# A change to a kernel

A Trainium2 kernel in Tile for eight cores. Each change is traced through the code before it is run; then its result is given, and at the end why.

## The inputs

From the reference program:

~~~python
kernel_name = 'mk_conv_preact_d1_conv_nchw64_f793cb'
~~~

The reference program's inputs, by name, type and shape, before any split over the cores:

~~~text
x: bfloat16 [8, 64, 224, 224]
L0_conv_W_id: bfloat16 [64, 64, 3, 3]
L0_conv_b_id: bfloat16 [64]
L0_conv_W_dl: bfloat16 [64, 64]
L0_conv_b_dl: bfloat16 [64]
L0_conv_W_al: bfloat16 [64, 64]
L0_conv_b_al: bfloat16 [64]
L0_conv_W1_low: bfloat16 [4, 64]
L0_conv_W2_low: bfloat16 [64, 4]
L0_conv_W_dh: bfloat16 [192, 192]
L0_conv_b_dh: bfloat16 [192]
L0_conv_W_ah: bfloat16 [192, 192]
L0_conv_b_ah: bfloat16 [192]
L0_conv_W1_high: bfloat16 [12, 192]
L0_conv_W2_high: bfloat16 [192, 12]
L0_conv_W_enc: bfloat16 [64, 256, 3, 3]
L0_conv_b_enc: bfloat16 [64]
~~~

## The kernel

This version passes the check below.

~~~python
import numpy as np
import ml_dtypes
import concourse.bass as bass
import concourse.tile as tile
from concourse import mybir
from concourse.libnrt import (
    PhysicalAddress,
    get_dma_mask_from_physical,
    logical_to_physical_core_id,
)
BF = mybir.dt.bfloat16
F32 = mybir.dt.float32
ALU = mybir.AluOpType
ACTF = mybir.ActivationFunctionType
AX = mybir.AxisListType
NC = 8
H = W = 224
C = 64
RS = H // NC
HALF = RS // 2
NK = HALF // 2
GN_N = 2 * H * W
EPS = 1e-5
DEC_LO = [-0.07576571478927333, -0.02963552764599851, 0.49761866763201545, 0.8037387518059161, 0.29785779560527736, -0.09921954357684722, -0.012603967262037833, 0.0322231006040427]
DEC_HI = [-0.0322231006040427, -0.012603967262037833, 0.09921954357684722, 0.29785779560527736, -0.8037387518059161, 0.49761866763201545, 0.02963552764599851, -0.07576571478927333]
MX = [0, 0, 6, 0, 0, 1, 1, 4, 5, 1, 3, 0, 0, 0, 3, 2]
MY = [0, 1, 0, 5, 2, 0, 2, 0, 0, 6, 0, 4, 6, 3, 5, 2]
def input_shard_spec():
    return {}
def _dilate(f, d):
    g = np.zeros((len(f) - 1) * d + 1)
    g[::d] = f
    return g
def _tables():
    base = np.convolve(_dilate(DEC_LO, 1), _dilate(DEC_LO, 2))
    gL = np.convolve(base, _dilate(DEC_LO, 4))
    gH = np.convolve(base, _dilate(DEC_HI, 4))
    n = H
    circ = {}
    for name, g in (("L", gL), ("H", gH)):
        m = np.zeros((n, n))
        for k, v in enumerate(g):
            m[np.arange(n), (np.arange(n) + k) % n] += v
        circ[name] = m
    def basis(u):
        b = np.cos(np.pi * u * (np.arange(n) + 0.5) / n) / np.sqrt(n)
        return b * np.sqrt(2.0) if u != 0 else b
    bs = np.stack([basis(u * 32) for u in range(7)], axis=1)
    proj = np.concatenate([circ["L"].T @ bs, circ["H"].T @ bs], axis=1)
    f = np.zeros((NC, 80, 2, 2, 74))
    for r in range(NC):
        for q in range(40):
            for par in range(2):
                rel = 2 * q + par if q < 39 else -2 + par
                for g in range(2):
                    dst = f[r, 40 * g + q, par, g]
                    for rho in range(30):
                        k = rel + 1 - rho
                        row = RS * r - 1 + rho
                        if 0 <= k < len(gL) and 0 <= row < H:
                            dst[2 * rho] = gL[k]
                            dst[2 * rho + 1] = gH[k]
                    if 0 <= rel < RS:
                        dst[60:74] = proj[RS * r + rel]
    ind = np.zeros((NC, 10, 4, W))
    for r in range(NC):
        for t, row in enumerate((RS * r, RS * r + 5, RS * r + 5, RS * r + RS - 1)):
            for dy in range(3):
                for dx in range(3):
                    for w in range(W):
                        ind[r, dy * 3 + dx, t, w] = 0 <= row + dy - 1 < H and 0 <= w + dx - 1 < W
            ind[r, 9, t, :] = 1
    hm = np.ones((NC, 128, 2))
    hm[0, :, 0] = 0
    hm[NC - 1, :, 1] = 0
    wf = np.zeros((112, 2, 462))
    for h in range(2):
        rows = slice(112 * h, 112 * h + 112)
        wf[:, h, 0:224] = circ["L"].T[rows]
        wf[:, h, 224:448] = circ["H"].T[rows]
        wf[:, h, 448:462] = proj[rows]
    psum = proj.sum(axis=0)
    d8 = (np.outer(psum, psum) / NC).reshape(2, 7, 2, 7).transpose(0, 2, 1, 3).reshape(196)
    dsum = np.array([bs[:, MX[g]].sum() * bs[:, MY[g]].sum() for g in range(16)])
    mask = np.zeros((49, 256))
    cf = np.zeros((128, 420))
    for o in range(256):
        g = o // 4 if o < 64 else (o - 64) // 12
        mask[MX[g] * 7 + MY[g], o] = 1
        if o < 64:
            cf[o, 384] = dsum[g]
        else:
            cf[(o - 64) % 96, 385 + (o - 64) // 96] = dsum[g]
    cf[:, 0:128] = np.kron(np.eye(64), np.ones((2, 2))) / GN_N
    for i in range(2):
        for c in range(64):
            for j in range(2):
                cf[i * 64 + c, 128 + 128 * i + j * 64 + c] = 1
    cf[:, 387] = 1.0
    gains = {"L": gL.sum(), "H": gH.sum()}
    for half, hh in enumerate("LH"):
        for kt, ww in enumerate("LH"):
            cf[64 * half : 64 * half + 64, 388 + kt] = -gains[hh] * gains[ww]
    for p in range(9):
        cf[p, 390 + p] = 1.0
    for p in range(128):
        cf[p, 400 + p % 2] = 1.0
        cf[p, 402 + p % 4] = 1.0
    cg = np.zeros((64, 452))
    cg[:, 0:196] = d8[None, :]
    cg[0:49, 196:452] = mask
    bf = ml_dtypes.bfloat16
    return dict(
        pf=f.reshape(NC, 80, 296).astype(bf),
        pi=ind.reshape(NC, 10, 896).astype(bf),
        hm=hm.astype(np.float32),
        wf=wf.reshape(112, 924).astype(bf),
        cf=cf.astype(np.float32),
        cg=cg.astype(np.float32),
        cb=np.eye(128).astype(bf),
    )
def kernel(tc, ins, outs):
    nc = tc.nc
    P = {k.replace("L0_conv_", ""): v for k, v in ins.items()}
    x = ins["x"]
    out = outs[0]
    T = _tables()
    dram = {k: nc.inline_tensor(v, name="tab_" + k) for k, v in T.items()}
    groups = [list(range(NC))]
    PE = nc.tensor
    V = nc.vector
    S = nc.scalar
    G = nc.gpsimd
    ET = mybir.EngineType
    from contextlib import ExitStack
    with ExitStack() as es:
        es.enter_context(tc.manual_schedule(engines={ET.PE, ET.Activation, ET.DVE, ET.SP}))
        cp = es.enter_context(tc.sbuf_pool(name="cp", bufs=1))
        pA = es.enter_context(tc.psum_pool(name="pA", bufs=2))
        pB = es.enter_context(tc.psum_pool(name="pB", bufs=2))
        pC = es.enter_context(tc.psum_pool(name="pC", bufs=2))
        pid = nc.sync.partition_id()
        X = [cp.tile([128, 30, W], BF, name=f"X{p}") for p in range(4)]
        S1 = cp.tile([112, 2, 74, 64], BF, name="S1")
        bands = cp.tile([128, 30, 2, W], BF, name="bands")
        E = cp.tile([128, NK, 448], BF, name="E")
        cfT = cp.tile([128, 420], F32, name="cfT")
        cgT = cp.tile([64, 452], F32, name="cgT")
        cbT = cp.tile([128, 128], BF, name="cbT")
        pfT = cp.tile([80, 296], BF, name="pfT")
        indT = cp.tile([128, 4, W], BF, name="indT")
        hmT = cp.tile([128, 2], F32, name="hmT")
        wfT = cp.tile([112, 924], BF, name="wfT")
        junk = cp.tile([128, 8, W], BF, name="junk")
        x0s = ExitStack()
        x0p = x0s.enter_context(tc.sbuf_pool(name="x0p", bufs=1))
        x0 = x0p.tile([80, 32, 2, W], BF, name="x0")
        WidN = x0p.tile([64, 576], BF, name="WidN")
        WencN = x0p.tile([64, 2304], BF, name="WencN")
        WalN = cp.tile([64, 64], BF, name="WalN")
        WahN = x0p.tile([96, 2, 192], BF, name="WahN")
        WdlN = cp.tile([64, 64], BF, name="WdlN")
        WdhN = x0p.tile([96, 2, 192], BF, name="WdhN")
        W1lN = cp.tile([4, 64], BF, name="W1lN")
        W1hN = cp.tile([12, 192], BF, name="W1hN")
        W2lN = cp.tile([64, 4], BF, name="W2lN")
        W2hN = cp.tile([96, 2, 12], BF, name="W2hN")
        bvec = cp.tile([128, 8], BF, name="bvec")
        Bt = cp.tile([128, 64], BF, name="Bt")
        wz = cp.tile([128, 512], BF, name="wz")
        V.memset(wz[:], 0.0)
        V.memset(Bt[:], 0.0)
        V.memset(bvec[:], 0.0)
        V.memset(indT[:], 0.0)
        ident = cbT
        S.dma_start(out=cbT[:], in_=dram["cb"][:, :])
        S.dma_start(out=WencN[:], in_=P["W_enc"][:, :, :, :].rearrange("o c a b -> o (c a b)"))
        S.dma_start(out=WidN[:], in_=P["W_id"][:, :, :, :].rearrange("o c a b -> o (c a b)"))
        S.dma_start(out=WdlN[:], in_=P["W_dl"][:, :])
        S.dma_start(out=WdhN[:], in_=P["W_dh"][:, :].rearrange("(k p) c -> p k c", k=2))
        WencR = x0p.tile([64, 9, 256], BF, name="WencR")
        WidR = x0p.tile([64, 9, 64], BF, name="WidR")
        G.tensor_copy(WencR[:], WencN[:].rearrange("p (c t) -> p t c", t=9))
        G.tensor_copy(WidR[:], WidN[:].rearrange("p (c t) -> p t c", t=9))
        xv = x[:, :, :, :].rearrange("b c (r q two) w -> b r q c two w", r=NC, two=2)
        xr = x[:, :, :, :].rearrange("b c (r h) w -> b c r h w", r=NC)
        nb1 = (pid + 1) % NC
        nb2 = (pid + 2) % NC
        nb7 = (pid + 7) % NC
        def load_rows(p, a, b):
            nc.sync.dma_start(
                out=X[p][:, 1 + a : 1 + b, :],
                in_=xr[2 * p : 2 * p + 2, :, bass.ds(pid, 1), a:b].rearrange("b c o h w -> (b c) (o h) w"),
            )
        def load_halo(p):
            nc.sync.dma_start(
                out=X[p][:, 0:1, :],
                in_=xr[2 * p : 2 * p + 2, :, bass.ds(nb7, 1), 27:28].rearrange("b c o h w -> (b c) (o h) w"),
            )
            nc.sync.dma_start(
                out=X[p][:, 29:30, :],
                in_=xr[2 * p : 2 * p + 2, :, bass.ds(nb1, 1), 0:1].rearrange("b c o h w -> (b c) (o h) w"),
            )
        def load_x0(blk, lo, n, q0, c0, c1, eng=nc.sync):
            for g in range(2):
                eng.dma_start(
                    out=x0[40 * g + lo : 40 * g + lo + n, c0:c1, :, :],
                    in_=xv[0, bass.ds(blk, 1), q0 : q0 + n, 32 * g + c0 : 32 * g + c1].rearrange("o q c t w -> (o q) c t w"),
                )
        load_rows(0, 0, 14)
        load_rows(0, 14, 28)
        nc.sync.dma_start(out=pfT[0:80, :], in_=dram["pf"][bass.ds(pid, 1), :, :].rearrange("o p e -> (o p) e"))
        load_x0(nb7, 39, 1, 13, 0, 32)
        for c0, c1 in ((0, 9), (9, 21), (21, 32)):
            load_x0(pid, 0, 14, 0, c0, c1)
            load_x0(nb1, 14, 14, 0, c0, c1)
            load_x0(nb2, 28, 11, 0, c0, c1)
            if c0 == 0:
                nc.sync.dma_start(out=cfT[:], in_=dram["cf"][:, :])
        nc.sync.dma_start(out=wfT[:], in_=dram["wf"][:, :])
        nc.sync.dma_start(out=cgT[:], in_=dram["cg"][:, :])
        nc.sync.dma_start(out=hmT[:], in_=dram["hm"][bass.ds(pid, 1), :, :].rearrange("o p e -> (o p) e"))
        load_halo(0)
        nc.sync.dma_start(out=WalN[:], in_=P["W_al"][:, :])
        nc.sync.dma_start(out=WahN[:], in_=P["W_ah"][:, :].rearrange("(k p) c -> p k c", k=2))
        nc.sync.dma_start(out=indT[0:10], in_=dram["pi"][bass.ds(pid, 1), :, :].rearrange("o p (a b) -> (o p) a b", a=4))
        def load_pair(p):
            load_rows(p, 0, 14)
            load_rows(p, 14, 28)
            load_halo(p)
        load_pair(1)
        G.dma_start(out=W1lN[:], in_=P["W1_low"][:, :])
        G.dma_start(out=W1hN[:], in_=P["W1_high"][:, :])
        G.dma_start(out=W2lN[:], in_=P["W2_low"][:, :])
        G.dma_start(out=W2hN[:], in_=P["W2_high"][:, :].rearrange("(k p) c -> p k c", k=2))
        col = lambda nm, a, b: P[nm][a:b].rearrange("(p one) -> p one", one=1)
        G.dma_start(out=bvec[0:64, 1:2], in_=col("b_dl", 0, 64))
        G.dma_start(out=bvec[0:96, 2:3], in_=col("b_dh", 0, 96))
        G.dma_start(out=bvec[0:96, 3:4], in_=col("b_dh", 96, 192))
        G.dma_start(out=bvec[0:64, 0:1], in_=col("b_id", 0, 64))
        G.dma_start(out=bvec[64:128, 0:1], in_=col("b_id", 0, 64))
        G.dma_start(out=bvec[0:64, 4:5], in_=col("b_al", 0, 64))
        G.dma_start(out=bvec[0:96, 5:6], in_=col("b_ah", 0, 96))
        G.dma_start(out=bvec[0:96, 6:7], in_=col("b_ah", 96, 192))
        G.dma_start(out=Bt[9:10, :], in_=P["b_enc"][:].rearrange("(one p) -> one p", one=1))
        Gm = cfT[:, 0:128]
        Rm = [cfT[:, 128:256], cfT[:, 256:384]]
        DCOL = cfT[0:96, 384:387]
        ONE = cfT[:, 387:388]
        NGAIN = cfT[:, 388:390]
        I9 = cfT[0:9, 390:399]
        SEL2 = cfT[:, 400:402]
        SEL4 = cfT[:, 402:406]
        D8 = cgT[:, 0:196]
        MASK = cgT[0:49, 196:452]
        def warm(n):
            for _ in range(n):
                ps = pA.tile([128, 512], F32, name="psWm", tag="a")
                PE.matmul(ps[:], wz[:, 0:128], wz[:], start=True, stop=True)
        W1T = cp.tile([96, 3, 12], BF, name="W1T")
        W2T = cp.tile([12, 3, 96], BF, name="W2T")
        WdT = cp.tile([64, 4, 192], BF, name="WdT")
        Wt = cp.tile([128, 9, 64], BF, name="Wt")
        WencT = x0p.tile([96, 3, 9, 64], BF, name="WencT")
        id2 = cp.tile([128, 64], BF, name="id2")
        bv = cp.tile([128, 8], F32, name="bv")
        bdD = cp.tile([96, 3], F32, name="bdD")
        V.memset(W1T[:], 0.0)
        V.memset(W2T[:], 0.0)
        V.memset(WencT[64:96, 0], 0.0)
        spl = ((0, 5), (5, 9))
        banks = [(pA, "a"), (pA, "a"), (pB, "b0"), (pB, "b1"), (pC, "c"), (pC, "c"), (pB, "b0"), (pB, "b1")]
        rot = [0]
        def bank(name):
            pool, tag = banks[rot[0] % 8]
            rot[0] += 1
            return pool.tile([128, 8, 64], F32, name=name, tag=tag)
        def id_transposes(s):
            t0, t1 = spl[s]
            ps = bank("psW")
            for t in range(t0, t1):
                for hh in range(2):
                    PE.matmul(ps[64 * hh : 64 * hh + 64, t - t0, :], WidR[:, t, :], ident[0:64, 0:64], start=True, stop=True)
            S.copy(Wt[:, t0:t1], ps[:, 0 : t1 - t0, :])
        def enc_transposes(blk, s):
            k0, kn = ((0, 64), (64, 96), (160, 96))[blk]
            t0, t1 = spl[s]
            ps = bank("psE")
            for t in range(t0, t1):
                PE.matmul(ps[0:kn, t - t0, :], WencR[:, t, k0 : k0 + kn], ident[0:64, 0:64], start=True, stop=True)
            S.copy(WencT[0:kn, blk, t0:t1], ps[0:kn, 0 : t1 - t0, :])
        def wd_transposes():
            ps = pA.tile([128, 512], F32, name="psM", tag="a")
            PE.matmul(ps[0:64, 0:64], WdlN[:], ident[0:64, 0:64], start=True, stop=True)
            for k in range(2):
                PE.matmul(ps[0:64, 192 + 96 * k : 288 + 96 * k], WdhN[:, k, 0::3], ident[0:96, 0:96], start=True, stop=True)
            V.tensor_copy(WdT[:, 0, 0:64], ps[0:64, 0:64])
            V.tensor_copy(WdT[:, 1, :], ps[0:64, 192:384])
            ps = pA.tile([128, 512], F32, name="psM", tag="a")
            for b in range(1, 3):
                for k in range(2):
                    PE.matmul(ps[0:64, 192 * (b - 1) + 96 * k : 192 * (b - 1) + 96 * k + 96], WdhN[:, k, b::3], ident[0:96, 0:96], start=True, stop=True)
            V.tensor_copy(WdT[:, 2:4, :], ps[0:64, 0:384].rearrange("p (a b) -> p a b", a=2))
        def mlp_transposes():
            ps = pA.tile([128, 512], F32, name="psM", tag="a")
            PE.matmul(ps[0:64, 0:4], W1lN[:], ident[0:4, 0:4], start=True, stop=True)
            for k in range(2):
                PE.matmul(ps[0:96, 12 + 12 * k : 24 + 12 * k], W1hN[:, 96 * k : 96 * k + 96], ident[0:12, 0:12], start=True, stop=True)
            PE.matmul(ps[0:4, 64:128], W2lN[:], ident[0:64, 0:64], start=True, stop=True)
            for k in range(2):
                PE.matmul(ps[0:12, 128 + 96 * k : 224 + 96 * k], W2hN[:, k, :], ident[0:96, 0:96], start=True, stop=True)
            V.tensor_copy(W1T[0:64, 0, 0:4], ps[0:64, 0:4])
            V.tensor_copy(W1T[:, 1:3, :], ps[0:96, 12:36].rearrange("p (a b) -> p a b", a=2))
            V.tensor_copy(W2T[0:4, 0, 0:64], ps[0:4, 64:128])
            V.tensor_copy(W2T[:, 1:3, :], ps[0:12, 128:320].rearrange("p (a b) -> p a b", a=2))
        st = cp.tile([128, 4, 2], F32, name="st")
        sa = cp.tile([128, 4, 2], F32, name="sa")
        bn = cp.tile([128, 4, 14, 6], F32, name="bn")
        mv = cp.tile([128, 4, 3], F32, name="mv")
        def stat_v(p, q):
            V.bn_stats(bn[:, p, q], X[p][:, 1 + 2 * q : 3 + 2 * q, :].rearrange("p a b -> p (a b)"))
        def stat_a(p, na):
            src = X[p][:, 29 - na : 29, :]
            S.activation(junk[:, 0:na], src, ACTF.Square, accum_out=sa[:, p, 1:2])
            S.activation(junk[:, 0:na], src, ACTF.Identity, accum_out=sa[:, p, 0:1])
        def stat_end(p, na):
            nd = RS - na
            V.bn_aggr(mv[:, p, 0:2], bn[:, p, 0 : nd // 2])
            V.scalar_tensor_tensor(mv[:, p, 2:3], mv[:, p, 0:1], mv[:, p, 0:1], mv[:, p, 1:2], ALU.mult, ALU.add)
            if na:
                V.scalar_tensor_tensor(st[:, p, 0:1], mv[:, p, 0:1], float(nd * W), sa[:, p, 0:1], ALU.mult, ALU.add)
                V.scalar_tensor_tensor(st[:, p, 1:2], mv[:, p, 2:3], float(nd * W), sa[:, p, 1:2], ALU.mult, ALU.add)
            else:
                V.tensor_scalar(st[:, p, :], mv[:, p, 0:3:2], float(nd * W), None, ALU.mult)
        def allgather(dst, src):
            with tc.collective(replica_groups=groups, sems=1, shared_outs=[dst]) as cc:
                inc = cc.remote_dma_broadcast_einops(dst, src, remote_sem=cc.sems[0], repeat="R v e -> S (R v) e")
                cc.wait_inc(cc.sems[0], inc, acquire=[dst])
        def exchange(p0, n):
            nv = 2 * n
            ps = pC.tile([128, 512], F32, name="psX", tag="c")
            PE.matmul(ps[0:nv, 0:128], st[:, p0 : p0 + n, :].rearrange("p a b -> p (a b)"), Gm, start=True, stop=True)
            mine = cp.tile([nv, 128], F32, name=f"mine{p0}")
            V.tensor_copy(mine[:], ps[0:nv, 0:128])
            every = cp.tile([8 * nv, 128], F32, name=f"every{p0}")
            allgather(every[:], mine[:])
            return every
        mean = cp.tile([128, 5], F32, name="mean")
        rstd = cp.tile([128, 5], F32, name="rstd")
        sdv = cp.tile([128, 5], F32, name="sdv")
        shift = cp.tile([128, 5], F32, name="shift")
        cbias = cp.tile([128, 2, 4], F32, name="cbias")
        Wc = cp.tile([128, 4, 64], BF, name="Wc")
        edge = cp.tile([128, 4, 4], F32, name="edge")
        dummy = cp.tile([1, 1], F32, name="dummy")
        oneb = cp.tile([128, 1], BF, name="oneb")
        def affine(ps, cols, n, after=None):
            src = ps[:, 0 : 2 * n].rearrange("p (a b) -> p a b", b=2)
            sc = cp.tile([128, 2, n], F32, name=f"sc{cols.start}")
            dm = mean[:, cols]
            V.tensor_copy(dm, src[:, :, 0])
            V.tensor_tensor(sc[:, 0], dm, dm, ALU.mult)
            V.tensor_tensor(sc[:, 1], src[:, :, 1], sc[:, 0], ALU.subtract)
            V.tensor_scalar(sc[:, 1], sc[:, 1], 0.0, EPS, ALU.max, ALU.add)
            S.activation(sdv[:, cols], sc[:, 1], ACTF.Sqrt)
            if after:
                after()
            V.reciprocal(rstd[:, cols], sdv[:, cols])
            V.scalar_tensor_tensor(shift[:, cols], dm, -1.0, rstd[:, cols], ALU.mult, ALU.mult)
        def fold(p0, n):
            sl = slice(p0, p0 + n)
            ps2 = pC.tile([128, 512], F32, name="psR2", tag="c")
            for i in range(2):
                PE.matmul(ps2[:, 4 * i : 4 * i + n], Rm[i], mean[:, sl], start=True, stop=True)
            V.tensor_scalar(cbias[:, :, sl], ps2[:, 0:8].rearrange("p (a b) -> p a b", a=2)[:, :, 0:n], bv[:, 0:1], None, ALU.add)
            for p in range(p0, p0 + n):
                V.scalar_tensor_tensor(Wc[:, p, :], id2[:], sdv[:, p : p + 1], Wt[:, 4, :], ALU.mult, ALU.add)
        def norm_halo(p):
            for e in range(2):
                V.tensor_tensor(edge[:, p, 2 * e : 2 * e + 1], rstd[:, p : p + 1], hmT[:, e : e + 1], ALU.mult)
                V.tensor_tensor(edge[:, p, 2 * e + 1 : 2 * e + 2], shift[:, p : p + 1], hmT[:, e : e + 1], ALU.mult)
                row = 29 * e
                V.tensor_scalar(X[p][:, row, :], X[p][:, row, :], edge[:, p, 2 * e : 2 * e + 1], edge[:, p, 2 * e + 1 : 2 * e + 2], ALU.mult, ALU.add)
        def norm(p, a, b):
            V.tensor_scalar(X[p][:, a:b, :], X[p][:, a:b, :], rstd[:, p : p + 1], shift[:, p : p + 1], ALU.mult, ALU.add)
        fv = pfT[:].rearrange("p (a b) -> p a b", a=2)
        S1e = [S1[:, h].rearrange("p k (g c) -> p c g k", g=2) for h in range(2)]
        ev = [0]
        def step1(c0, n):
            for h in range(2):
                ps = pB.tile([128, 512], F32, name="ps1", tag=f"b{ev[0] % 2}")
                for ci in range(n):
                    for par in range(2):
                        PE.matmul(
                            ps[0:112, 148 * ci : 148 * ci + 148],
                            x0[:, c0 + ci, par, 112 * h : 112 * h + 112],
                            fv[:, par, :],
                            start=par == 0,
                            stop=par == 1,
                        )
                eng = S.copy if ev[0] % 2 else V.tensor_copy
                eng(S1e[h][:, c0 : c0 + n], ps[0:112, 0 : 148 * n].rearrange("p (c g k) -> p c g k", g=2, k=74))
                ev[0] += 1
        bsh = cp.tile([128, 2, 3], F32, name="bsh")
        scl = cp.tile([128, 3], F32, name="scl")
        def step2(rho, both=False):
            ps = pC.tile([128, 512], F32, name="ps2", tag="c")
            for h in range(2):
                PE.matmul(ps[:, 0:448], S1[:, h, 2 * rho : 2 * rho + 2, :].rearrange("p a b -> p (a b)"), wfT[:, 462 * h : 462 * h + 448], start=h == 0, stop=h == 1)
            e = 1 if rho == 0 else 2 if rho == 29 else 0
            for kt in range(2):
                src = ps[:, 224 * kt : 224 * kt + 224]
                if both and kt:
                    V.tensor_scalar(bands[:, rho, kt, :], src, scl[:, e : e + 1], bsh[:, kt, e : e + 1], ALU.mult, ALU.add)
                else:
                    S.activation(bands[:, rho, kt, :], src, ACTF.Identity, bias=bsh[:, kt, e : e + 1], scale=scl[:, e : e + 1])
        rng = {0: (slice(1, 224), slice(0, 223)), 1: (slice(0, 224), slice(0, 224)), 2: (slice(0, 223), slice(1, 224))}
        taps = [4, 1, 7, 0, 3, 6, 2, 5, 8]
        Weff = cp.tile([128, 2, 9, 64], BF, name="Weff")
        lk = cp.tile([128, 448], F32, name="lk")
        def enc(k):
            ps = pA.tile([128, 2, W], F32, name="psEn", tag="a")
            for n, (kt, t) in enumerate([(kt, t) for kt in range(2) for t in taps]):
                dy, dx = divmod(t, 3)
                oc, ic = rng[dx]
                for j in range(2):
                    r0 = 14 * j + 2 * k + dy
                    PE.matmul(ps[64 * j : 64 * j + 64, :, oc], Weff[:, kt, t, :], bands[:, r0 : r0 + 2, kt, ic], start=n == 0, stop=False)
            for j in range(2):
                t0 = 0 if (j == 0 and k == 0) else 2 if (j == 1 and k == NK - 1) else 1
                PE.matmul(ps[64 * j : 64 * j + 64], Bt[:], indT[:, t0 : t0 + 2, :], start=False, stop=True)
            pf = ps[:].rearrange("p a b -> p (a b)")
            S.activation(lk[:], pf, ACTF.Copy, scale=0.01)
            V.tensor_tensor(E[:, k, :], pf, lk[:], ALU.max)
        def conv(k, p, pt=None, n0=0, n1=9):
            if pt is None:
                pt = [pB.tile([128, 512], F32, name=f"pt{i}", tag=f"b{i}") for i in range(2)]
            for n, t in list(enumerate(taps))[n0:n1]:
                dy, dx = divmod(t, 3)
                oc, ic = rng[dx]
                for j in range(2):
                    for i in range(2):
                        r0 = 14 * j + 2 * k + dy
                        hs = slice(64 * i, 64 * i + 64)
                        w = Wc[hs, p, :] if t == 4 else Wt[hs, t, :]
                        PE.matmul(
                            pt[i][64 * j : 64 * j + 64, 0:448].rearrange("p (a b) -> p a b", a=2)[:, :, oc],
                            w,
                            X[p][hs, r0 : r0 + 2, ic],
                            start=n == 0,
                            stop=n == 8,
                        )
            return pt
        def evict(k, p, pt, stage, pp):
            for i in range(2):
                V.scalar_tensor_tensor(stage[:, pp, i, :], pt[i][:, 0:448], cbias[:, i, p : p + 1], E[:, k, :], ALU.add, ALU.add)
        S.activation(dummy[:], wz[0:1, 0:1], ACTF.Sqrt)
        warm(13)
        for blk in range(3):
            for sp in range(2):
                enc_transposes(blk, sp)
            warm(1)
        id_transposes(0)
        warm(1)
        id_transposes(1)
        NA = 8
        for q in range(5):
            stat_v(0, q)
        V.tensor_copy(id2[0:64, :], ident[0:64, 0:64])
        V.tensor_copy(id2[64:128, :], ident[64:128, 64:128])
        for q in range(5, 10):
            stat_v(0, q)
        stat_a(0, NA)
        stat_end(0, NA)
        warm(8)
        step1(0, 3)
        warm(1)
        step1(3, 3)
        ev0 = exchange(0, 1)
        warm(1)
        step1(6, 3)
        wd_transposes()
        mlp_transposes()
        warm(1)
        for c0 in (9, 12, 15):
            step1(c0, 3)
            warm(1)
        V.tensor_copy(oneb[:], ONE)
        V.tensor_copy(bv[:], bvec[:])
        V.tensor_tensor(bdD[:], bv[0:96, 1:4], DCOL, ALU.mult)
        psd = pC.tile([128, 512], F32, name="psd", tag="c")
        PE.matmul(psd[:, 0:2], ev0[:], SEL2[0:16, :], start=True, stop=True)
        PE.matmul(psd[0:64, 2:4], ev0[:, 0:64], SEL2[0:16, :], start=True, stop=True)
        PE.matmul(psd[64:128, 2:4], ev0[:, 0:64], SEL2[0:16, :], start=True, stop=True)
        src = psd[:, 0:4].rearrange("p (a b) -> p a b", b=2)
        sc = cp.tile([128, 2, 2], F32, name="sc0")
        c5 = slice(0, 5, 4)
        step1(18, 3)
        V.tensor_copy(mean[:, c5], src[:, :, 0])
        V.tensor_tensor(sc[:, 0], mean[:, c5], mean[:, c5], ALU.mult)
        V.tensor_tensor(sc[:, 1], src[:, :, 1], sc[:, 0], ALU.subtract)
        V.tensor_scalar(sc[:, 1], sc[:, 1], 0.0, EPS, ALU.max, ALU.add)
        S.activation(sdv[:, c5], sc[:, 1], ACTF.Sqrt)
        warm(1)
        step1(21, 3)
        warm(1)
        m0, a0 = mean[:, 4:5], rstd[:, 4:5]
        V.reciprocal(rstd[:, c5], sdv[:, c5])
        WdS = cp.tile([64, 4, 192], BF, name="WdS")
        nm0 = cp.tile([64, 1], F32, name="nm0")
        V.tensor_scalar(nm0[:], mean[0:64, 4:5], -1.0, None, ALU.mult)
        V.tensor_copy(scl[:, 0:1], a0)
        step1(24, 3)
        V.tensor_scalar(WdS[:, 0, 0:64], WdT[:, 0, 0:64], rstd[0:64, 4:5], None, ALU.mult)
        V.tensor_scalar(WdS[:, 1:4, :], WdT[:, 1:4, :], rstd[0:64, 4:5], None, ALU.mult)
        warm(1)
        step1(27, 3)
        for e in range(2):
            V.tensor_tensor(scl[:, 1 + e : 2 + e], a0, hmT[:, e : e + 1], ALU.mult)
        step1(30, 2)
        for kt in range(2):
            V.tensor_scalar(bsh[:, kt, :], scl[:], m0, NGAIN[:, kt : kt + 1], ALU.mult, ALU.mult)
        S.activation(dummy[:], wz[0:1, 0:1], ACTF.Sigmoid)
        V.scalar_tensor_tensor(shift[:, 0:1], mean[:, 0:1], -1.0, rstd[:, 0:1], ALU.mult, ALU.mult)
        norm_halo(0)
        psz = pC.tile([128, 512], F32, name="psz", tag="c")
        psz4 = psz[0:64, 0:196].rearrange("p (h a u v) -> p h a u v", h=2, a=2, u=7)
        for hu in range(2):
            for u in range(7):
                for h in range(2):
                    PE.matmul(
                        psz4[:, hu, :, u, :],
                        S1[:, h, 60 + 7 * hu + u, :],
                        wfT[:, 462 * h + 448 : 462 * h + 462],
                        start=h == 0,
                        stop=h == 1,
                    )
        zg = cp.tile([64, 4, 49], BF, name="zg")
        V.scalar_tensor_tensor(zg[:].rearrange("p a b -> p (a b)"), D8, nm0[:], psz[0:64, 0:196], ALU.mult, ALU.add)
        step2(0)
        psp = pA.tile([128, 512], F32, name="psp", tag="a")
        PE.matmul(psp[0:49, 0:64], zg[:, 0, :], WdS[:, 0, 0:64], start=True, stop=True)
        for b in range(3):
            PE.matmul(psp[0:49, 64:256], zg[:, 1 + b, :], WdS[:, 1 + b, :], start=b == 0, stop=b == 2)
        pm = x0p.tile([49, 256], BF, name="pm")
        V.tensor_tensor(pm[:], psp[0:49, 0:256], MASK, ALU.mult)
        step2(1)
        psy = pA.tile([128, 512], F32, name="psy", tag="a")
        PE.matmul(psy[0:1, 0:256], oneb[0:49, :], pm[:], start=True, stop=True)
        ymine = x0p.tile([1, 256], BF, name="ymine")
        V.tensor_copy(ymine[:], psy[0:1, 0:256])
        yall = cp.tile([8, 256], BF, name="yall")
        allgather(yall[:], ymine[:])
        for rho in (2, 3, 14):
            step2(rho, True)
        step2(15)
        fold(0, 1)
        warm(1)
        psq = pA.tile([128, 512], F32, name="psq", tag="a")
        for k, o0 in enumerate((0, 64, 160)):
            PE.matmul(psq[0:96, k : k + 1], yall[:, o0 : o0 + 96], oneb[0:8, :], start=True, stop=True)
        yv = cp.tile([96, 3], BF, name="yv")
        V.tensor_tensor(yv[:], psq[0:96, 0:3], bdD[:], ALU.add)
        V.memset(X[2][0:1, 1, 0:2], 0.0)
        V.memset(X[2][0:1, 15, 0:2], 0.0)
        load_pair(2)
        load_pair(3)
        warm(1)
        psh = pA.tile([128, 512], F32, name="psh", tag="a")
        PE.matmul(psh[0:12, 0:1], W1T[:, 0, :], yv[:, 0:1], start=True, stop=True)
        for k in range(2):
            PE.matmul(psh[0:12, 1:2], W1T[:, 1 + k, :], yv[:, 1 + k : 2 + k], start=k == 0, stop=k == 1)
        hid = cp.tile([12, 2], BF, name="hid")
        V.tensor_scalar(hid[:], psh[0:12, 0:2], 0.0, None, ALU.max)
        warm(1)
        pss = pA.tile([128, 512], F32, name="pss", tag="a")
        PE.matmul(pss[0:96, 0:1], W2T[:, 0, :], hid[:, 0:1], start=True, stop=True)
        for k in range(2):
            PE.matmul(pss[0:96, 1 + k : 2 + k], W2T[:, 1 + k, :], hid[:, 1:2], start=True, stop=True)
        sg = cp.tile([96, 3], F32, name="sg")
        S.activation(sg[:], pss[0:96, 0:3], ACTF.Sigmoid)
        norm(0, 1, 4)
        norm(0, 14, 18)
        sWl = x0p.tile([64, 64], BF, name="sWl")
        sWh = x0p.tile([96, 2, 192], BF, name="sWh")
        sba = x0p.tile([96, 3, 9], BF, name="sba")
        V.tensor_scalar(sWl[:], WalN[:], sg[0:64, 0:1], None, ALU.mult)
        for k in range(2):
            V.tensor_scalar(sWh[:, k], WahN[:, k], sg[:, 1 + k : 2 + k], None, ALU.mult)
        step2(16, True)
        step2(17, True)
        for blk in range(3):
            S.activation(sba[:, blk], bv[0:96, 4 + blk : 5 + blk].to_broadcast([96, 9]), ACTF.Copy, scale=sg[:, blk : blk + 1])
        for kt in range(2):
            for s, (t0, t1) in enumerate(spl):
                ps = (pC if kt else pA).tile([128, 8, 64], F32, name="psF", tag="c" if kt else "a")
                if kt == 0:
                    PE.matmul(ps[0:64, 0 : t1 - t0, :], sWl[:], WencT[0:64, 0, t0:t1, :], start=True, stop=True)
                    hb = ((64, 1),)
                else:
                    hb = ((0, 0), (64, 2))
                for p0, b in hb:
                    for k in range(2):
                        PE.matmul(ps[p0 : p0 + 64, 0 : t1 - t0, :], sWh[:, k, b::3], WencT[:, 1 + k, t0:t1, :], start=k == 0, stop=k == 1)
                (S.copy if s else V.tensor_copy)(Weff[:, kt, t0:t1], ps[:, 0 : t1 - t0, :])
        b9 = x0p.tile([9, 9, 64], F32, name="b9")
        for t0, t1 in spl:
            ps9 = pB.tile([128, 8, 64], F32, name="ps9", tag="b0" if t0 else "b1")
            for blk in range(3):
                PE.matmul(ps9[0:9, 0 : t1 - t0, :], sba[:, blk, :], WencT[:, blk, t0:t1, :], start=blk == 0, stop=blk == 2)
            V.tensor_tensor(b9[:, t0:t1], ps9[0:9, 0 : t1 - t0, :], I9[:, t0:t1].rearrange("p (a one) -> p a one", one=1).to_broadcast([9, t1 - t0, 64]), ALU.mult)
        with nc.allow_low_precision("bias row"):
            V.tensor_reduce(Bt[0:9, :], b9[:].rearrange("p t o -> p o t"), AX.X, ALU.add)
        pools = {}
        ov = out[:, :, :, :].rearrange("b o (r j k) w -> r j o b (k w)", r=NC, j=2)
        nship = [0]
        def ship(k, b0, n, stage):
            nb = 2 * n
            land = pools["lnd"].tile([128, 7, 4, 448], BF, name="land")
            inc = sum(
                get_dma_mask_from_physical(logical_to_physical_core_id(r, 0), logical_to_physical_core_id(0, 0)).bit_count()
                for r in range(1, NC)
            )
            with tc.collective(
                replica_groups=groups, sems=1, shared_outs=[land[:]], alternate_barrier_sems=True, stream=f"ship{nship[0] % 2}"
            ) as cc:
                nship[0] += 1
                for arm in tc.SwitchCoreId([ET.Pool, ET.SP], n=128):
                    lg = arm.logical
                    r = lg % NC
                    if r == 0:
                        cc.wait_entry_barrier(synchronizes=[land[:]])
                        cc.wait_inc(cc.sems[0], inc, acquire=[land[:]])
                        for rr in range(NC):
                            for j in range(2):
                                src = (
                                    stage[64 * j : 64 * j + 64, 0:n].rearrange("p a b e -> p (a b) e")
                                    if rr == 0
                                    else land[64 * j : 64 * j + 64, rr - 1, 0:nb]
                                )
                                nc.sync.dma_start(
                                    out=ov[rr, j, :, b0 : b0 + nb, 448 * k : 448 * k + 448],
                                    in_=src,
                                )
                    else:
                        tgt = PhysicalAddress.from_phys(logical_to_physical_core_id(lg - r, arm.node_id_4), node_id=arm.node_id_4)
                        mask = get_dma_mask_from_physical(arm.pa.phys, tgt.phys)
                        cc.remote_dma(
                            land[:, r - 1, 0:nb].rearrange("p a e -> p (a e)"),
                            stage[:, 0:n].rearrange("p a b e -> p (a b e)"),
                            remote_sem=cc.sems[0],
                            pid=tgt.pnc,
                            routing_id=tgt.rid,
                            dma_engine_mask=mask,
                        )
        def new_stage():
            return pools["stg"].tile([128, 2, 2, 448], BF, name="stage")
        norm(0, 4, 14)
        norm(0, 18, 29)
        x0s.close()
        pools["stg"] = es.enter_context(tc.sbuf_pool(name="stg", bufs=3))
        pools["lnd"] = es.enter_context(tc.sbuf_pool(name="lnd", bufs=2))
        for q in range(3):
            stat_v(1, q)
        enc(0)
        pt = conv(0, 0)
        stage = new_stage()
        evict(0, 0, pt, stage, 0)
        ship(0, 0, 1, stage)
        S.activation(dummy[:], wz[0:1, 0:1], ACTF.Sqrt)
        for q in range(3, 10):
            stat_v(1, q)
        stat_a(1, NA)
        stat_end(1, NA)
        for rho in (4, 5, 18, 19):
            step2(rho)
        ev1 = exchange(1, 1)
        enc(1)
        psr = pC.tile([128, 512], F32, name="psr", tag="c")
        PE.matmul(psr[:, 0:2], ev1[:], SEL2[0:16, :], start=True, stop=True)
        affine(psr, slice(1, 2), 1)
        fold(1, 1)
        norm_halo(1)
        norm(1, 1, 29)
        pt = conv(0, 1)
        stage = new_stage()
        evict(0, 1, pt, stage, 0)
        ship(0, 2, 1, stage)
        state = dict(enc=1, step2=1)
        def chunk(k, hh, mid=None):
            stage = new_stage()
            for pp in range(2):
                pt = conv(k, 2 * hh + pp)
                evict(k, 2 * hh + pp, pt, stage, pp)
                if pp == 0 and mid:
                    mid()
            ship(k, 4 * hh, 2, stage)
        def nxt(k):
            for rho in (2 * k + 2, 2 * k + 3, 2 * k + 16, 2 * k + 17):
                if rho < 14 or rho > 17:
                    step2(rho)
            enc(k)
        def stats23(p):
            for q in range(10):
                stat_v(p, q)
            stat_a(p, NA)
            stat_end(p, NA)
        chunk(1, 0, lambda: nxt(2))
        stats23(2)
        chunk(2, 0, lambda: nxt(3))
        stats23(3)
        ev2 = exchange(2, 2)
        chunk(3, 0)
        psr = pC.tile([128, 512], F32, name="psr", tag="c")
        PE.matmul(psr[:, 0:4], ev2[:], SEL4[0:32, :], start=True, stop=True)
        affine(psr, slice(2, 4), 2)
        fold(2, 2)
        for p in (2, 3):
            norm_halo(p)
            norm(p, 1, 29)
        chunk(0, 1, lambda: nxt(4))
        chunk(1, 1)
        chunk(4, 0, lambda: nxt(5))
        chunk(2, 1)
        chunk(5, 0, lambda: nxt(6))
        chunk(3, 1)
        chunk(6, 0)
        chunk(4, 1)
        chunk(5, 1)
        chunk(6, 1)
~~~

## The check

Each version is built for the chip and then run in the instruction-level simulator with its race detector on. The run must end, and the outputs must be finite and agree with the reference within bounds. A version can fail by a data race, a semaphore race, a deadlock, NaN or inf, wrong values, a read of memory that it has not written, or a refusal by the build. The simulator fills memory that was never written with NaN and refuses most reads of bytes that still belong to an earlier tile. Tile gives a tile its slot at its first write; tiles of one tag take their slots in the order in which the code first writes them, while other ready work may be reordered; a deadlock over slots is found when the kernel is built.

## Change 1, to the kernel above

~~~diff
--- before.py
+++ after.py
@@ -180,8 +180,6 @@
         S.dma_start(out=WdhN[:], in_=P["W_dh"][:, :].rearrange("(k p) c -> p k c", k=2))
         WencR = x0p.tile([64, 9, 256], BF, name="WencR")
         WidR = x0p.tile([64, 9, 64], BF, name="WidR")
-        G.tensor_copy(WencR[:], WencN[:].rearrange("p (c t) -> p t c", t=9))
-        G.tensor_copy(WidR[:], WidN[:].rearrange("p (c t) -> p t c", t=9))
         xv = x[:, :, :, :].rearrange("b c (r q two) w -> b r q c two w", r=NC, two=2)
         xr = x[:, :, :, :].rearrange("b c (r h) w -> b c r h w", r=NC)
         nb1 = (pid + 1) % NC
@@ -269,6 +267,8 @@
         V.memset(W2T[:], 0.0)
         V.memset(WencT[64:96, 0], 0.0)
         spl = ((0, 5), (5, 9))
+        V.tensor_copy(WencR[:], WencN[:].rearrange("p (c t) -> p t c", t=9))
+        S.copy(WidR[:], WidN[:].rearrange("p (c t) -> p t c", t=9))
         banks = [(pA, "a"), (pA, "a"), (pB, "b0"), (pB, "b1"), (pC, "c"), (pC, "c"), (pB, "b0"), (pB, "b1")]
         rot = [0]
         def bank(name):
@@ -294,13 +294,13 @@
             PE.matmul(ps[0:64, 0:64], WdlN[:], ident[0:64, 0:64], start=True, stop=True)
             for k in range(2):
                 PE.matmul(ps[0:64, 192 + 96 * k : 288 + 96 * k], WdhN[:, k, 0::3], ident[0:96, 0:96], start=True, stop=True)
-            V.tensor_copy(WdT[:, 0, 0:64], ps[0:64, 0:64])
-            V.tensor_copy(WdT[:, 1, :], ps[0:64, 192:384])
+            S.copy(WdT[:, 0, 0:64], ps[0:64, 0:64])
+            S.copy(WdT[:, 1, :], ps[0:64, 192:384])
             ps = pA.tile([128, 512], F32, name="psM", tag="a")
             for b in range(1, 3):
                 for k in range(2):
                     PE.matmul(ps[0:64, 192 * (b - 1) + 96 * k : 192 * (b - 1) + 96 * k + 96], WdhN[:, k, b::3], ident[0:96, 0:96], start=True, stop=True)
-            V.tensor_copy(WdT[:, 2:4, :], ps[0:64, 0:384].rearrange("p (a b) -> p a b", a=2))
+            S.copy(WdT[:, 2:4, :], ps[0:64, 0:384].rearrange("p (a b) -> p a b", a=2))
         def mlp_transposes():
             ps = pA.tile([128, 512], F32, name="psM", tag="a")
             PE.matmul(ps[0:64, 0:4], W1lN[:], ident[0:4, 0:4], start=True, stop=True)
@@ -309,10 +309,8 @@
             PE.matmul(ps[0:4, 64:128], W2lN[:], ident[0:64, 0:64], start=True, stop=True)
             for k in range(2):
                 PE.matmul(ps[0:12, 128 + 96 * k : 224 + 96 * k], W2hN[:, k, :], ident[0:96, 0:96], start=True, stop=True)
-            V.tensor_copy(W1T[0:64, 0, 0:4], ps[0:64, 0:4])
-            V.tensor_copy(W1T[:, 1:3, :], ps[0:96, 12:36].rearrange("p (a b) -> p a b", a=2))
-            V.tensor_copy(W2T[0:4, 0, 0:64], ps[0:4, 64:128])
-            V.tensor_copy(W2T[:, 1:3, :], ps[0:12, 128:320].rearrange("p (a b) -> p a b", a=2))
+            mlp_ps.append(ps)
+        mlp_ps = []
         st = cp.tile([128, 4, 2], F32, name="st")
         sa = cp.tile([128, 4, 2], F32, name="sa")
         bn = cp.tile([128, 4, 14, 6], F32, name="bn")
@@ -404,7 +402,8 @@
         bsh = cp.tile([128, 2, 3], F32, name="bsh")
         scl = cp.tile([128, 3], F32, name="scl")
         def step2(rho, both=False):
-            ps = pC.tile([128, 512], F32, name="ps2", tag="c")
+            pool, tag = (pC, "c") if not both or rho % 2 else (pB, f"b{rho // 2 % 2}")
+            ps = pool.tile([128, 512], F32, name="ps2", tag=tag)
             for h in range(2):
                 PE.matmul(ps[:, 0:448], S1[:, h, 2 * rho : 2 * rho + 2, :].rearrange("p a b -> p (a b)"), wfT[:, 462 * h : 462 * h + 448], start=h == 0, stop=h == 1)
             e = 1 if rho == 0 else 2 if rho == 29 else 0
@@ -461,33 +460,33 @@
                 enc_transposes(blk, sp)
             warm(1)
         id_transposes(0)
+        id_transposes(1)
         warm(1)
-        id_transposes(1)
-        NA = 8
-        for q in range(5):
-            stat_v(0, q)
-        V.tensor_copy(id2[0:64, :], ident[0:64, 0:64])
-        V.tensor_copy(id2[64:128, :], ident[64:128, 64:128])
-        for q in range(5, 10):
+        wd_transposes()
+        warm(2)
+        mlp_transposes()
+        warm(2)
+        NA = 6
+        for q in range(11):
             stat_v(0, q)
         stat_a(0, NA)
         stat_end(0, NA)
-        warm(8)
+        V.tensor_copy(W1T[0:64, 0, 0:4], mlp_ps[0][0:64, 0:4])
+        V.tensor_copy(W1T[:, 1:3, :], mlp_ps[0][0:96, 12:36].rearrange("p (a b) -> p a b", a=2))
+        V.tensor_copy(W2T[0:4, 0, 0:64], mlp_ps[0][0:4, 64:128])
+        V.tensor_copy(W2T[:, 1:3, :], mlp_ps[0][0:12, 128:320].rearrange("p (a b) -> p a b", a=2))
         step1(0, 3)
         warm(1)
         step1(3, 3)
         ev0 = exchange(0, 1)
         warm(1)
-        step1(6, 3)
-        wd_transposes()
-        mlp_transposes()
-        warm(1)
-        for c0 in (9, 12, 15):
-            step1(c0, 3)
-            warm(1)
+        V.tensor_copy(id2[0:64, :], ident[0:64, 0:64])
+        V.tensor_copy(id2[64:128, :], ident[64:128, 64:128])
         V.tensor_copy(oneb[:], ONE)
         V.tensor_copy(bv[:], bvec[:])
         V.tensor_tensor(bdD[:], bv[0:96, 1:4], DCOL, ALU.mult)
+        for c0 in (6, 9, 12, 15, 18):
+            step1(c0, 3)
         psd = pC.tile([128, 512], F32, name="psd", tag="c")
         PE.matmul(psd[:, 0:2], ev0[:], SEL2[0:16, :], start=True, stop=True)
         PE.matmul(psd[0:64, 2:4], ev0[:, 0:64], SEL2[0:16, :], start=True, stop=True)
@@ -495,15 +494,12 @@
         src = psd[:, 0:4].rearrange("p (a b) -> p a b", b=2)
         sc = cp.tile([128, 2, 2], F32, name="sc0")
         c5 = slice(0, 5, 4)
-        step1(18, 3)
         V.tensor_copy(mean[:, c5], src[:, :, 0])
         V.tensor_tensor(sc[:, 0], mean[:, c5], mean[:, c5], ALU.mult)
         V.tensor_tensor(sc[:, 1], src[:, :, 1], sc[:, 0], ALU.subtract)
         V.tensor_scalar(sc[:, 1], sc[:, 1], 0.0, EPS, ALU.max, ALU.add)
         S.activation(sdv[:, c5], sc[:, 1], ACTF.Sqrt)
-        warm(1)
         step1(21, 3)
-        warm(1)
         m0, a0 = mean[:, 4:5], rstd[:, 4:5]
         V.reciprocal(rstd[:, c5], sdv[:, c5])
         WdS = cp.tile([64, 4, 192], BF, name="WdS")
@@ -513,7 +509,6 @@
         step1(24, 3)
         V.tensor_scalar(WdS[:, 0, 0:64], WdT[:, 0, 0:64], rstd[0:64, 4:5], None, ALU.mult)
         V.tensor_scalar(WdS[:, 1:4, :], WdT[:, 1:4, :], rstd[0:64, 4:5], None, ALU.mult)
-        warm(1)
         step1(27, 3)
         for e in range(2):
             V.tensor_tensor(scl[:, 1 + e : 2 + e], a0, hmT[:, e : e + 1], ALU.mult)
@@ -668,7 +663,7 @@
         evict(0, 0, pt, stage, 0)
         ship(0, 0, 1, stage)
         S.activation(dummy[:], wz[0:1, 0:1], ACTF.Sqrt)
-        for q in range(3, 10):
+        for q in range(3, (RS - NA) // 2):
             stat_v(1, q)
         stat_a(1, NA)
         stat_end(1, NA)
@@ -701,7 +696,7 @@
                     step2(rho)
             enc(k)
         def stats23(p):
-            for q in range(10):
+            for q in range((RS - NA) // 2):
                 stat_v(p, q)
             stat_a(p, NA)
             stat_end(p, NA)
~~~

### Trace

1. The diff in order.
 - The two `G.tensor_copy` that fill WencR and WidR go. `V.tensor_copy` and `S.copy` replace them, placed after the memset of WencT.
 - wd_transposes evicts with `S.copy` (PSUM tag "a" into WdT).
 - mlp_transposes no longer evicts; it stores its "a" tile in `mlp_ps`.
 - step2 picks pC "c", or pB b0/b1 when `both` is set and rho is even.
 - The opening is reordered: id_transposes twice, wd, warm(2), mlp, warm(2), NA = 6, eleven stat_v, then the four mlp evictions.
 - id2, oneb, bv and bdD move behind exchange(0, 1). step1(6..18) form one loop before psd, and several warm calls go.
 - Both later statistics loops use `(RS - NA) // 2`.

2. WencR and WidR. WencN and WidN are loaded by `S.dma_start` before either copy in the code, and both are whole-tile writes. The view "p (c t) -> p t c" with t=9 turns 2304 into [64, 9, 256] and 576 into [64, 9, 64], matching the destinations. Both operands are bf16 in SBUF with one tensor input, so there is no two-quadrant hazard and no narrow PSUM write. Can the new places block the queue that feeds them? On ACT all five loads precede `S.copy(WidR[:]...)`. On DVE the earlier work is only memsets, including those of bvec and Bt, which the G loads wait for; these come first, so no ring forms. The readers id_transposes and enc_transposes come later, and Tile makes the edges to PE. Closed.

3. Removed G work: the remaining G entries are DMAs, and the readers' dependences now name DVE and ACT as writers. No manual semaphore was attached to the removed copies.

4. bank() rotation. Six enc calls take a, a, b0, b1, c, c and two id calls take b0, b1: eight entries, the same order as before. Dropping the warm between the id calls removes one "a" tile only. Wt[:, 0:5] and Wt[:, 5:9] are still both written.

5. wd_transposes on ACT. ScalarE may read PSUM; the destination WdT is SBUF bf16. The regions are [0, 0:64] from columns 0:64, [1] from 192:384 and [2:4] from 0:384 of the second tile, all columns the matmuls wrote on partitions 0:64. The later `V.tensor_scalar(WdS[:, 1:4, :], WdT[:, 1:4, :]...` reads exactly what was written, and slot 0 is read at 0:64 only. The writer is now ACT and the reader DVE, a tracked edge. No loss here.

6. The held psM tile of mlp_transposes. Tag "a" has two slots. First trip: wd uses two tiles, warm(2) two more, mlp one (call its slot s), then warm(2) writes two. Warm #1 can take the other slot; warm #2 needs either warm #1's slot after its release, or s. Question: if it waits for s, does that close a cycle? Release of s needs the four V copies after `stat_end(0, NA)`. DVE before them holds eleven stat_v (X[0], SP loads) and stat_end, which needs `sa` from stat_a. ACT before stat_a holds the enc and id copies and the wd copies, whose matmuls sit before mlp on PE. Nothing among these needs warm #2 or step1. PE may stand at warm #2 until DVE arrives, and DVE does arrive. `st` is consumed only by exchange, later on PE.

7. Could warm overwrite mlp_ps before its readers? The release depends on all accessors of the tile, including the late V copies, so the tile keeps its slot until the last of them. Two live tiles do not share a bank, so the warm matmul's clearing of its bank leaves psM alone as well. `mlp_ps = []` runs before the first call, so the closure finds the name.

8. Content of the four evictions: W1T[0:64, 0, 0:4], W1T[:, 1:3] from 12:36, W2T[0:4, 0, 0:64] from 64:128, W2T[:, 1:3] from 128:320. They equal the removed lines, and the memsets of W1T and W2T precede them on the same engine. Their consumers psh and pss are far later. The inputs W1lN, W1hN, W2lN and W2hN come from G DMAs that depend on nothing PE does.

9. Statistics with NA = 6. nd = 22. q = 0 reads rows 1:3, q = 5 rows 11:13, q = 10 rows 21:23. stat_a takes X rows 23:29. Together rows 1..28, each once. bn_aggr takes 0:11 of 14, all written; the weight is 22*224. junk has 8 rows and 6 are used. For p = 1, range(3) then range(3, 11); for p = 2 and 3, range(11). A missed loop would have left NaN in bn; none is missed.

10. step1 coverage: 0, 3, 6, 9, 12, 15, 18, 21, 24, 27 by three, then 30 by two, giving 32 channels. ps1 alternates b0 and b1 with alternating DVE and ACT evictions; eleven calls have 22 halves. psd is in "c", untouched by step1. DVE meets the step1(18) eviction before the psd copies, and PE issues step1(18) before psd, so both queues agree. ACT has its odd evictions before Sqrt(c5). sc0 still gets both halves.

11. All remain written earlier. cbT and cfT are DMA loads with tracked edges.

12. step2 banks. `(pC, "c") if not both or rho % 2 else ...`: rho 2 gives b1, 3 gives c, 14 gives b1 (7 % 2), 15 c, 16 b0, 17 c. The tile shape is the same [128, 512] F32, one bank. The b1 slots were freed by step1 evictions. ACT reads kt 0 and DVE reads kt 1 of one bank; two readers on one bank would collide on the chip, but the Tile page says any same-bank pair of two engines in a tensor is serialized, whichever pool holds it.

13. Does the move make a slot ring? Tag "c" is written in order 0, 1, 3, 15, psR2, after psz; each eviction is queued on ACT or DVE ahead of the consumers that follow. For b0 and b1, ps9 and then pt in conv follow 14 and 16, whose evictions precede the ps9 reads on DVE. All released.

14. SBUF and PSUM totals are unchanged: no new tile, still eight banks. ship, allgather and their semaphores are untouched.

15. Weighing: no fault was met in the traced places. The riskiest access is the late DVE read of `mlp_ps[0]` past two further "a" tiles, which the release-after-all-accessors rule closes, with DVE free to reach it independently of the waiting PE. The remaining doubt is how the builder treats that wait under the fixed per-engine order; a refusal there would be a deadlock. The forecast is a pass.

Verdict before the run: it passes the check (chance of passing: 85 in 100).

### Result

The version passed the check.

## Why change 1 passed

A near version read memory that it had not written, or went out of bounds:

~~~text
concourse.bass_interp.WorkerFailure: Worker process crashed during simulation: 1 (exit code 1), 2 (exit code 1), 3 (exit code 1), 4 (exit code 1), 5 (exit code 1), 6 (exit code 1), 7 (exit code 1), 8 (exit code 1)
Worker 1 raised RuntimeError: Attempt to read data for sbuf tensor bn_217 (id: 47) accessed memory that's partially uninitialized
(The other workers' errors are in this exception's `raised`, and on stderr.)
~~~

From that version to this one:

~~~diff
--- before.py
+++ after.py
@@ -664,5 +664,5 @@
         ship(0, 0, 1, stage)
         S.activation(dummy[:], wz[0:1, 0:1], ACTF.Sqrt)
-        for q in range(3, 10):
+        for q in range(3, (RS - NA) // 2):
             stat_v(1, q)
         stat_a(1, NA)
@@ -697,5 +697,5 @@
             enc(k)
         def stats23(p):
-            for q in range(10):
+            for q in range((RS - NA) // 2):
                 stat_v(p, q)
             stat_a(p, NA)
~~~

The easiest place to break is the new `NA = 6`. It makes `nd = RS - na` equal to 22, so stat_end reads `bn[:, p, 0 : nd // 2]`, eleven entries, and each stat_v call writes one. For p = 0 `for q in range(11):` writes them all. For p = 1 `range(3)` and then `for q in range(3, (RS - NA) // 2):` write 0 to 10, and in stats23 `for q in range((RS - NA) // 2):` does so for p = 2 and 3. stat_a covers the remaining rows 23:29.

The near version differs only in those two loop bounds. `range(3, 10)` and `range(10)` leave q = 10 unwritten while bn_aggr reads it. The message, a read of `bn_217` that is "partially uninitialized", fits that. It does not print p; likely p = 1, since that stat_end comes first in the code.

The rule is the check's: a version can fail by a read of memory that it has not written, as the near version does at bn_aggr's read of bn. The four late copies from `mlp_ps[0]` also hold: their tile keeps its slot until its last reader, and nothing DVE does before them waits on the warm tiles behind it. The simulator pass settles nothing about the chip.

The trace in hindsight. The forecast was right, and step 9 decided it by counting eleven entries for every p.
- Step 1, "id2, oneb, bv and bdD move behind exchange(0, 1)": only id2 does; the other three already stood behind it and now come ahead of the later step1 calls.
- Step 4, "Dropping the warm between the id calls removes one "a" tile only": that `warm(1)` is kept, after `id_transposes(1)`; no tile goes there. Step 1's list of the opening leaves that `warm(1)` out too.
- Step 9, "would have left NaN in bn": this holds for the memory, which the simulator fills so, but no NaN travels on; the near run stops at the read itself, as partially uninitialized.

The result settles step 15's doubt about slots: this build found no deadlock.

To carry over. When a change alters how rows are split between two statistics paths, recount for every p that the writing loops cover each entry the aggregation reads, including loops far from the constant.
